# A change to a kernel

A Trainium2 kernel in raw Bass. Each change is traced through the code before it is run; then its result is given, and at the end why.

## The reference

~~~python
import numpy as np
import jax
import jax.numpy as jnp
def _softmax(x, axis=-1):
    return jax.nn.softmax(x, axis=axis)
def _gelu(x):
    return jax.nn.gelu(x, approximate=True)
def _silu(x):
    return jax.nn.silu(x)
def _sigmoid(x):
    return jax.nn.sigmoid(x)
def _layernorm(x, axis=-1, eps=1e-05):
    m = jnp.mean(x, axis=axis, keepdims=True)
    v = jnp.var(x, axis=axis, keepdims=True)
    return (x - m) / jnp.sqrt(v + eps)
def _scatter_add(tgt, idx, src, axis=0):
    return tgt.at[idx].add(src)
def _segment_sum(src, seg, n):
    return jax.ops.segment_sum(src, seg, n)
kernel_name = 'mk_gnn_preln_d2_gnn_r8_f19c20'
def setup_inputs(seed: int=0):
    np.random.seed(seed)
    _w = jnp.asarray
    def _rec_inputs():
        import jax
        import jax.numpy as jnp
        _gk = jax.random.key(seed)
        x = -0.000202 + 1 * jax.random.normal(jax.random.fold_in(_gk, 1), (6250, 128), jnp.float32)
        _s = jax.random.randint(jax.random.fold_in(_gk, 2), (100000,), 0, 6250, jnp.int32)
        _d = jax.random.randint(jax.random.fold_in(_gk, 3), (100000,), 0, 6250, jnp.int32)
        _loop = jnp.arange(6250, dtype=jnp.int32)
        src = jnp.concatenate([_s, _d, _loop])
        dst = jnp.concatenate([_d, _s, _loop])
        _o = jnp.argsort(dst, stable=True)
        src = src[_o]
        dst = dst[_o]
        edge_attr_64 = 0.000189758 + 1.00013 * jax.random.normal(jax.random.fold_in(_gk, 12), (206250, 64), jnp.float32)
        return (x, src, dst, edge_attr_64)
    x, src, dst, edge_attr_64 = _rec_inputs()
    def _L0_gnn_setup():
        import jax, jax.numpy as jnp
        import numpy as np
        N, E, IN, HID = (6250, 200000, 128, 128)
        def _gcn(x, W, b, src, dst, norm):
            h = x @ W
            msg = h[src] * norm[:, None]
            out = jax.ops.segment_sum(msg, dst, num_segments=N)
            return out + b
        key = jax.random.key(seed)
        k0, k1, k2, k3 = jax.random.split(key, 4)
        x = jax.random.normal(k0, (N, IN), dtype=jnp.float32)
        edges = jax.random.randint(k1, (2, E), 0, N, dtype=jnp.int64)
        W1 = jax.random.normal(k2, (IN, HID), dtype=jnp.float32) * (1.0 / np.sqrt(IN))
        b1 = jnp.zeros((HID,), jnp.float32)
        W2 = jax.random.normal(k3, (HID, IN), dtype=jnp.float32) * (1.0 / np.sqrt(HID))
        b2 = jnp.zeros((IN,), jnp.float32)
        return {'x': x, 'edges': edges, 'W1': W1, 'b1': b1, 'W2': W2, 'b2': b2}
    _L0_gnn_all = _L0_gnn_setup()
    _L0_gnn_in = {k: v for k, v in _L0_gnn_all.items() if k in ('W1', 'b1', 'W2', 'b2')}
    del _L0_gnn_all
    def _L1_gnn_setup():
        import jax, jax.numpy as jnp
        import numpy as np
        N_NODES = 6250
        N_EDGES = 100000
        N_GRAPHS = 64
        NEG_SLOPE = 0.01
        def leaky_relu(x):
            return jnp.where(x >= 0, x, NEG_SLOPE * x)
        key = jax.random.key(seed)
        ks = jax.random.split(key, 10)
        x = jax.random.normal(ks[0], (N_NODES, 128), dtype=jnp.float32)
        edge_index = jax.random.randint(ks[1], (2, N_EDGES), 0, N_NODES, dtype=jnp.int64)
        edge_attr = jax.random.normal(ks[2], (N_EDGES, 64), dtype=jnp.float32)
        u = jax.random.normal(ks[3], (N_GRAPHS, 64), dtype=jnp.float32)
        batch = jnp.sort(jax.random.randint(ks[4], (N_NODES,), 0, N_GRAPHS, dtype=jnp.int64))
        s1 = 1.0 / np.sqrt(256)
        w1 = jax.random.uniform(ks[5], (256, 256), jnp.float32, -s1, s1)
        b1 = jnp.zeros((256,), jnp.float32)
        w2 = jax.random.uniform(ks[6], (256, 256), jnp.float32, -s1, s1)
        b2 = jnp.zeros((256,), jnp.float32)
        w3 = jax.random.uniform(ks[7], (256, 128), jnp.float32, -s1, s1)
        b3 = jnp.zeros((128,), jnp.float32)
        return {'x': x, 'edge_index': edge_index, 'edge_attr': edge_attr, 'u': u, 'batch': batch, 'w1': w1, 'b1': b1, 'w2': w2, 'b2': b2, 'w3': w3, 'b3': b3}
    _L1_gnn_all = _L1_gnn_setup()
    _L1_gnn_in = {k: v for k, v in _L1_gnn_all.items() if k in ('u', 'w1', 'b1', 'w2', 'b2', 'w3', 'b3')}
    del _L1_gnn_all
    return {'x': x, 'src': src, 'dst': dst, 'edge_attr_64': edge_attr_64, 'L0_gnn_W1': _L0_gnn_in['W1'], 'L0_gnn_b1': _L0_gnn_in['b1'], 'L0_gnn_W2': _L0_gnn_in['W2'], 'L0_gnn_b2': _L0_gnn_in['b2'], 'L1_gnn_u': _L1_gnn_in['u'], 'L1_gnn_w1': _L1_gnn_in['w1'], 'L1_gnn_b1': _L1_gnn_in['b1'], 'L1_gnn_w2': _L1_gnn_in['w2'], 'L1_gnn_b2': _L1_gnn_in['b2'], 'L1_gnn_w3': _L1_gnn_in['w3'], 'L1_gnn_b3': _L1_gnn_in['b3']}
def reference(x, src, dst, edge_attr_64, L0_gnn_W1, L0_gnn_b1, L0_gnn_W2, L0_gnn_b2, L1_gnn_u, L1_gnn_w1, L1_gnn_b1, L1_gnn_w2, L1_gnn_b2, L1_gnn_w3, L1_gnn_b3):
    import jax
    import jax.numpy as jnp
    def _L0_gnn_ref(x, edges, W1, b1, W2, b2):
        import jax, jax.numpy as jnp
        import numpy as np
        N, E, IN, HID = (6250, 200000, 128, 128)
        def _gcn(x, W, b, src, dst, norm):
            h = x @ W
            msg = h[src] * norm[:, None]
            out = jax.ops.segment_sum(msg, dst, num_segments=N)
            return out + b
        self_loop = jnp.arange(N, dtype=edges.dtype)
        src = jnp.concatenate([edges[0], self_loop])
        dst = jnp.concatenate([edges[1], self_loop])
        deg = jax.ops.segment_sum(jnp.ones_like(dst, dtype=x.dtype), dst, num_segments=N)
        dis = jax.lax.rsqrt(jnp.maximum(deg, 1.0))
        norm = dis[src] * dis[dst]
        h = jax.nn.relu(_gcn(x, W1, b1, src, dst, norm))
        h = jax.nn.relu(_gcn(h, W2, b2, src, dst, norm))
        return (x + h) * 0.5
    def _L1_gnn_ref(x, edge_index, edge_attr, u, batch, w1, b1, w2, b2, w3, b3):
        import jax, jax.numpy as jnp
        import numpy as np
        N_NODES = 6250
        N_EDGES = 100000
        N_GRAPHS = 64
        NEG_SLOPE = 0.01
        def leaky_relu(x):
            return jnp.where(x >= 0, x, NEG_SLOPE * x)
        col = edge_index[1]
        agg = jax.ops.segment_sum(edge_attr, col, num_segments=x.shape[0])
        h = jnp.concatenate([x, agg, u[batch]], axis=1)
        h = leaky_relu(h @ w1 + b1)
        h = leaky_relu(h @ w2 + b2)
        return h @ w3 + b3
    edge_index = jnp.stack([src, dst])
    batch0 = jnp.zeros((6250,), jnp.int32)
    h = jnp.maximum(_layernorm(x, axis=-1), 0.0)
    x = x + _L0_gnn_ref(h, edge_index, L0_gnn_W1, L0_gnn_b1, L0_gnn_W2, L0_gnn_b2)
    h = jnp.maximum(_layernorm(x, axis=-1), 0.0)
    x = x + _L1_gnn_ref(h, edge_index, edge_attr_64, L1_gnn_u, batch0, L1_gnn_w1, L1_gnn_b1, L1_gnn_w2, L1_gnn_b2, L1_gnn_w3, L1_gnn_b3)
    return x
_drawn_inputs = setup_inputs
def setup_inputs(seed=0):
    import zlib
    import numpy as np
    out = dict(_drawn_inputs(seed))
    spreads = {'L0_gnn_b1': (0.0, 0.579),
     'L0_gnn_b2': (0.0, 0.332),
     'L1_gnn_b1': (0.0, 0.652),
     'L1_gnn_b2': (0.0, 0.1),
     'L1_gnn_b3': (0.0, 0.1)}
    factors = {}
    for name, (base, spread) in spreads.items():
        noise = np.random.default_rng([zlib.crc32(name.encode()), seed]).standard_normal(out[name].shape)
        drawn = base * np.exp(spread * noise) if base else spread * noise
        out[name] = jnp.asarray(drawn.astype(out[name].dtype))
    for name, factor in factors.items():
        out[name] = (out[name] * factor).astype(out[name].dtype)
    return out
~~~

## The kernel

This version passes the check below. Parts that the changes do not touch are left out, as marked.

~~~python
from contextlib import ExitStack
import concourse.bass as bass
from concourse import mybir
ALU = mybir.AluOpType
ACT = mybir.ActivationFunctionType
AX = mybir.AxisListType
F32 = mybir.dt.float32
F16 = mybir.dt.float16
I32 = mybir.dt.int32
I16 = mybir.dt.int16
P = 128
N, F = 6250, 128
E = 206250
# ... lines 14 to 45 stand in the diff
            return ctx.enter_context(nc.sbuf_tensor(name, shape, dt))
        def ps(name, shape, ctx):
            return ctx.enter_context(nc.psum_tensor(name, shape, F32))
        def sem(name, ctx=top):
            return ctx.enter_context(nc.semaphore(name))
        def scratch(name, shape, dt):
            return nc.dram_tensor(name, shape, dt, kind="Internal").ap()
# ... lines 53 to 59 stand in the diff
        adj_d = scratch("adj_d", (P, HI, NP), F16)
        agg_d = scratch("agg_d", (EF, NP), F32)
# ... lines 62 to 73 stand in the diff
        class Chain:
            def __init__(self, eng, s):
                self.eng, self.s, self.n = eng, s, 0
            def step(self, ins):
                self.n += 1
                ins.then_inc(self.s, 1)
            def wait(self):
                self.eng.wait_ge(self.s, self.n)
            def link(self, ins):
                self.step(ins)
                self.wait()
# ... lines 85 to 88 left out
        def gate(eng, s, value):
            eng.wait_ge(s, value)
            eng.sem_inc(s_gate, 1)
# ... lines 92 to 118 left out
        with ExitStack() as ph:
            src_i = sb("src_i", [EPR, EPC], I32, ph)
            dst_i = sb("dst_i", [EPR, EPC], I32, ph)
# ... lines 122 to 128 stand in the diff
            heads_i = sb("heads_i", [1, NSR], I16, ph)
            heads = sb("heads", [1, NSR], F32, ph)
# ... lines 131 to 135 left out
            row_i = sb("row_i", [P, HI], I32, ph)
            firstT = sb("firstT", [HI, P], F32, ph)
            nextT = sb("nextT", [HI, P], F32, ph)
# ... lines 139 to 148 stand in the diff
            m, r, w, y = (sb(f"ln1_{n}", [P, HI], F32, ph) for n in "mrwy")
# ... lines 150 to 155 stand in the diff
            s_pads = sem("s_pads", ph)
            s_stored = sem("s_stored", ph)
# ... lines 158 to 163 left out
            s_firstT = sem("s_firstT", ph)
            s_first_d = sem("s_first_d", ph)
# ... lines 166 to 171 stand in the diff
            s_pad = sem("s_pad1", ph)
            s_x = sem("s_x1", ph)
# ... lines 174 to 176 left out
            block = ph.enter_context(nc.Block())
            @block.sync
            def _(sp):
                sp.dma_start(dst_i[:, :], dst.rearrange("(p c) -> p c", p=EPR)).then_inc(s_edges, 16)
                sp.dma_start(src_i[:, :], src.rearrange("(p c) -> p c", p=EPR)).then_inc(s_edges, 16)
                sp.wait_ge(s_pad, 1)
                load_nodes(sp, h, s_x)
                sp.wait_ge(s_codes, 1)
                sp.dma_start(dst_d[0:E].rearrange("(p c) -> p c", p=EPR), dst16[:, :]).then_inc(s_stored, 16)
                sp.wait_ge(s_pads, 2)
                sp.dma_start(dst_d[E:EP].rearrange("(p c) -> p c", p=P), dstpad[:, :]).then_inc(s_stored, 16)
                sp.wait_ge(s_stored, 32)
                with nc.allow_non_contiguous_dma(reason="one element of each row, once"):
                    sp.dma_start(heads_i[:, :], dst_d[0:NSR * SR].rearrange("(a r c) -> a r c", a=1, c=SR)[:, :, 0]
                                 ).then_inc(s_heads, 16)
# ... lines 192 to 212 stand in the diff
                               allow_small_or_imprecise_dtypes=True).then_inc(s_iota, 1)
                nc.gpsimd.iota(tgt[:, :], [[P, HI]], base=0, channel_multiplier=1,
# ... lines 215 to 230 stand in the diff
                    if k % SB == 0:
                        pool.wait_ge(s_rows_i, k // SB + 1)
                    nc.gpsimd.indirect_dma_start(
                        out=rows[:, k, :], out_offset=None,
                        in_=dst_d[0:NSR * SR].rearrange("(r c) -> r c", c=SR),
                        in_offset=bass.IndirectOffsetOnAxis(ap=row_i[:, k:k + 1], axis=0)).then_inc(s_rows[k // SB], 16)
            @block.vector
            def _(dve):
# ... lines 239 to 248 left out
                nc.vector.scalar_tensor_tensor(out=ql[:, :, 0], in0=dst_i[:, :], scalar=float(HI), in1=hi_i[:, :],
                                               op0=ALU.mult, op1=ALU.add).then_inc(s_codes, 1)
# ... lines 251 to 265 left out
                def act_root():
                    ch.link(nc.vector.tensor_copy(w[:, :], m[:, :]))
                    dve.sem_inc(s_lnvar, 1)
# ... lines 269 to 272 left out
                for k in range(HI):
# ... lines 274 to 276 left out
                    ch.step(nc.vector.tensor_scalar(cmp[:, k % 4, :], rows[:, k, :], tgt[:, k:k + 1], None,
                                                    ALU.is_lt, ALU.add, accum_out=cnt2[:, k:k + 1]))
                ch.wait()
                nc.vector.scalar_tensor_tensor(out=cnt[:, :], in0=cnt[:, :], scalar=float(SR), in1=cnt2[:, :],
# ... lines 281 to 296 stand in the diff
                ch.link(nc.vector.tensor_copy(rounds_i[:, :], rnd[:, :]))
                dve.wait_ge(s_root, 1)
                inverse_root(ch, disT[:, :], rootT[:, :], nextT[:, :], tmpT[:, :])
# ... lines 300 to 303 left out
            def _(act):
                act.wait_ge(s_lnvar, 1)
                nc.scalar.activation(r[:, :], m[:, :], ACT.Sqrt).then_inc(s_lnroot, 1)
                act.wait_ge(s_var, 1)
                nc.scalar.activation(rootT[:, :], nextT[:, :], ACT.Sqrt).then_inc(s_root, 1)
            @block.tensor
            def _(pe):
                pe.wait_ge(s_iota, 9)
                pe.wait_ge(s_heads_f, 1)
                nc.tensor.matmul(heads_p[:, 0:NSR], ones[:, :], heads[:, :], start=True, stop=True
# ... lines 314 to 319 stand in the diff
            AU = 7
# ... lines 321 to 323 left out
            hot = sb("ahot", [P, AU, AC, GN], F32, ph)
# ... lines 325 to 328 left out
            want = sb("want", [P, NG], F32, ph)
# ... lines 330 to 356 left out
            def _(pool):
# ... lines 358 to 364 left out
                nc.gpsimd.tensor_scalar(sdis[:, :], dis[:, :], SC1, 0.0, ALU.mult, ALU.add).then_inc(s_sdis, 1)
# ... lines 366 to 371 left out
            def _(act):
                for i, (k, n) in enumerate(BATCH):
# ... lines 374 to 376 left out
                    nc.scalar.copy(hT[:, i % 2, 0:n * P], tp[:, 0:n * P]).then_inc(s_kept, 1)
# ... lines 378 to 380 left out
                nc.scalar.copy(g_hi[:, :, :], t[:, :, :]).then_inc(s_hi, 1)
# ... lines 382 to 384 left out
            def _(sp):
                rounds = attr_rounds(sp)
                with sp.Fori(0, rounds) as r:
                    gate(sp, s_off, r + 1)
                    with sp.Fori(0, NG // AU) as i:
                        for k in range(AU):
                            at = sp.value_load(at_i[0:1, bass.ds(AU * i + k, 1)], min_val=0, max_val=E - ASLOTS)
                            sp.wait_ge(s_summed, (r * (NG // AU) + i) * AU + (k + 1))
# ... lines 393 to 398 left out
                sp.wait_ge(s_done, rounds)
# ... lines 400 to 402 left out
            def _(pe):
                rounds = attr_rounds(pe)
                pe.sem_inc(s_summed, AU)
                for i, (k, n) in enumerate(BATCH):
                    if i >= 1:
                        pe.wait_ge(s_kept, i)
                    for c in range(n):
                        ins = nc.tensor.transpose(tp[:, c * P:(c + 1) * P], h[:, k + c, :], ident[:, :])
                    ins.then_inc(s_turned, 1)
                with pe.Fori(0, rounds) as r:
                    with pe.Fori(0, NG // AU) as i:
                        for k in range(AU):
                            pe.wait_ge(s_loaded[k], (r * (NG // AU) + i + 1) * 32)
                            pe.wait_ge(s_hot, (r * (NG // AU) + i) * AU + (k + 1))
                            pe.wait_ge(s_added, (r * (NG // AU) + i) * AU + (k + 1))
                            for c in range(AC):
                                ins = nc.tensor.matmul(agg_p[k][:, :], rows[:, k, c, :], hot[:, k, c, :],
                                                       start=(c == 0), stop=(c == AC - 1))
                            ins.then_inc(s_summed, 1)
            @block.vector
            def _(dve):
# ... lines 424 to 430 stand in the diff
                    nc.vector.tensor_tensor(agg[:, bass.ds(g * GN, GN)], agg[:, bass.ds(g * GN, GN)],
                                            agg_p[k][:, :], ALU.add).then_inc(s_added, 1)
                def hot_group(r, i, k):
                    n = (r * (NG // AU) + i) * AU + k
                    g = AU * i + k
                    dve.wait_ge(s_loaded[k], (r * (NG // AU) + i + 1) * 32)
# ... lines 437 to 440 left out
                    nc.vector.scalar_tensor_tensor(out=arel[:, k, 1, :], in0=adst[:, k, :],
                                                   scalar=gbase[:, bass.ds(g, 1)], in1=arel[:, k, 0, :],
                                                   op0=ALU.add, op1=ALU.add).then_inc(s_dve, 1)
                    dve.wait_ge(s_dve, 2 * n + 3)
                    nc.vector.tensor_tensor(hot[:, k, :, :], iota_n[:, :].unsqueeze(1).to_broadcast([P, AC, GN]),
                                            arel[:, k, 1, :].unsqueeze(2).to_broadcast([P, AC, GN]),
                                            ALU.is_equal).then_inc(s_hot, 1)
                LAG = 3
                with dve.Fori(0, rounds) as r:
# ... lines 450 to 470 left out
                    gate(dve, s_done, r + 1)
        operand_ctx.close()
        def load_rounds(eng):
# ... lines 474 to 491 stand in the diff
                evicted = sem(f"evicted{layer}", ph)
                saved = sem(f"saved{layer}", ph)
                dense_done = sem(f"dense_done{layer}", ph)
                taken = sem(f"taken{layer}", ph)
                zeroed = sem(f"zeroed{layer}", ph)
                block = ph.enter_context(nc.Block())
                def either(eng, build):
                    rounds = load_rounds(eng)
                    if layer == 1:
                        build(eng, rounds)
                    else:
                        with eng.If(rounds > 1):
# ... lines 504 to 565 stand in the diff
                        nc.vector.tensor_tensor(
                            total[:, bass.ds(b * BN, BN)], total[:, bass.ds(b * BN, BN)],
                            dense_p[:, bass.ds(b % 2, 1), 0:BN].rearrange("p b n -> p (b n)"), ALU.add
# ... lines 569 to 619 stand in the diff
                    filler = g_hi[:, 0:BN // P + 1, :].rearrange("p h f -> p (h f)")[:, 0:BN]
                    def open_block(r, b):
                        gate(pe, evicted, r * NW + b * (BG * GW) + (BG * GW + 4))
                        gate(pe, taken, r * NB + b + 1)
                        nc.tensor.matmul(bank(b), zeros[:, :], filler, start=True, stop=False)
                    def multiply(b, j, k):
                        part = adj[:, bass.ds(b % 2, 1), bass.ds(j * HG + k, 1), :].rearrange("p b h n -> p (b h n)")
                        for g in (g_hi, g_lo):
                            nc.tensor.matmul(bank(b), g[:, bass.ds(j * HG + k, 1), :].rearrange("p h f -> p (h f)"),
                                             part, start=False, stop=False)
                    def close_block(b):
                        nc.tensor.matmul(bank(b), zeros[:, :], filler, start=False, stop=True
# ... lines 632 to 651 stand in the diff
                                    multiply(NB - 1, j, k)
                            close_block(NB - 1)
                    either(pe, build)
        def first_layer_end(total):
            with ExitStack() as ph:
# ... lines 657 to 661 left out
                mx = sb("mx1", [P, NB], F32, ph)
                m1 = sb("m1", [P, 1], F32, ph)
                sdis = sb("sdis2", [P, HI], F32, ph)
                node = sb("node", [P, HI, F], F32, ph)
# ... lines 666 to 679 left out
                block = ph.enter_context(nc.Block())
                @block.sync
                def _(sp):
                    sp.dma_start(disb[:, :], dis_d.rearrange("(a n) -> a n", a=1).to_broadcast([P, NP])
                                 ).then_inc(s_cur, 16)
                    sp.dma_start(cur[:, :], hT_d).then_inc(s_cur, 16)
                    sp.dma_start(W_sb[:, :], W1).then_inc(s_w, 16)
                    with nc.allow_non_contiguous_dma(reason="a bias, one element per partition"):
                        sp.dma_start(b_sb[:, :], b1.rearrange("(p a) -> p a", a=1)).then_inc(s_w, 16)
                    sp.wait_ge(s_hn, NB)
                    sp.dma_start(h1T_d, hn[:, :]).then_inc(s_out, 16)
                    sp.wait_ge(s_out, 16)
                @block.gpsimd
                def _(pool):
                    pool.wait_ge(s_max, 1)
                    nc.gpsimd.partition_all_reduce(m1[:, :], m1[:, :], P, bass.bass_isa.ReduceOp.max
                                                   ).then_inc(s_all, 1)
# ... lines 697 to 733 left out
                def _(act):
                    act.wait_ge(s_w, 32)
                    for c in range(NB):
                        act.wait_ge(s_lin, c + 1)
                        nc.scalar.activation(hn[:, c * BN:(c + 1) * BN], lin_p[:, c % 2, 0:BN], ACT.Relu,
                                             bias=b_sb[:, 0:1]).then_inc(s_hn, 1)
                    for i, (k, n) in enumerate(BATCH):
                        act.wait_ge(s_node, i + 1)
                        nc.scalar.copy(g_hi[:, k:k + n, :], node[:, k:k + n, :]).then_inc(s_hi, 1)
# ... lines 743 to 918 left out
                            def link(ins):
                                step[0] += 1
                                ins.then_inc(s_chain, 1)
                                dve.wait_ge(s_chain, c * CHAIN + step[0])
# ... lines 923 to 1099 left out
                def _(sp):
                    with sp.If(load_rounds(sp) > 1):
                        sp.dma_start(total_d, total[:, :]).then_inc(s_total, 16)
                        sp.wait_ge(s_total, 16)
                    with sp.Else():
                        sp.sem_inc(s_gate, 1)
# ... lines 1106 to 1130 left out
~~~

## The check

Each version is built for the chip and then run in the instruction-level simulator with its race detector on. The run must end, and the outputs must be finite and agree with the reference within bounds. A version can fail by a data race, a semaphore race, a deadlock, NaN or inf, wrong values, a read of memory that it has not written, or a refusal by the build. The simulator fills memory that was never written with NaN and refuses most reads of bytes that still belong to an earlier tile.

## Change 1, to the kernel above

~~~diff
--- before.py
+++ after.py
@@ -14,32 +14,39 @@
 HI = -(-N // P)
 NP = HI * P
 TAIL = N - (HI - 1) * P
-WN = 8
+PN = 2
+MV = PN * HI
+WP = 4
+WN = WP * PN
 NW = NP // WN
-WC = 3
-WSLOTS = WC * P
-MV = WN * HI
 GW = 8
+UW = 4
+UP = UW * WP
+GU = GW // UW
 GN = GW * WN
 NG = NW // GW
 BG = 7
 NB = NG // BG
 BN = BG * GN
 HG = HI // BG
+BP = BN // PN
+TP = BP // 2
+NT2 = 2 * NB
 AC = 19
 ASLOTS = AC * P
 EF = 64
 EPR, EPC = 125, 1650
-PADC = 1622
+PADC = 2
 EP = E + P * PADC
 SB = 7
 SR = 512
 NSR = -(-E // SR)
 BIG = 8192.0
+FAR = 1e6
 SC1 = 4096.0
 TOP = 16384.0
 EPS = 1e-5
-ROUNDS = -(-E // WSLOTS) + 1
+ROUNDS = -(-E // P) + 1
 def build(nc, x, src, dst, attr, W1, b1, W2, b2, u, w1, c1, w2, c2, w3, c3, out):
     with ExitStack() as top:
         def sb(name, shape, dt, ctx=top):
@@ -53,7 +60,7 @@
         ql_d = scratch("ql_d", (EP, 2), F32)
         dst_d = scratch("dst_d", (EP,), I16)
         first_d = scratch("first_d", (NP + P,), F32)
-        win_d = scratch("win_d", (NW + WN,), F32)
+        group_d = scratch("group_d", (NG + 2,), F32)
         dis_d = scratch("dis_d", (NP,), F32)
         hT_d = scratch("hT_d", (F, NP), F32)
         h1T_d = scratch("h1T_d", (F, NP), F32)
@@ -62,12 +69,12 @@
         ident = sb("ident", [P, P], F32)
         ones = sb("ones", [1, P], F32)
         dis = sb("dis", [P, HI], F32)
-        winf = sb("winf", [P, NW + WN], F32)
-        win_i = sb("win_i", [1, NW], I32)
+        gstart = sb("gstart", [P, NG + 2], F32)
+        pstart = sb("pstart", [TP, NT2], F32)
+        pcode = sb("pcode", [TP, NT2], F32)
         rounds_i = sb("rounds_i", [1, 2], I32)
         iota_mv = sb("iota_mv", [P, MV], F16)
-        iota_lo = sb("iota_lo", [P, P, WC], F16)
-        wcode = sb("wcode", [P, NW], F32)
+        iota_lo = sb("iota_lo", [P, P], F16)
         g_hi = sb("g_hi", [P, HI, F], F16)
         g_lo = sb("g_lo", [P, HI, F], F16)
         inv = sb("inv", [P, 1], F32)
@@ -122,7 +129,7 @@
             hi_i = sb("hi_i", [EPR, EPC], I32, ph)
             ql = sb("ql", [EPR, EPC, 2], F32, ph)
             dst16 = sb("dst16", [EPR, EPC], I16, ph)
-            qlpad = sb("qlpad", [P, PADC], F32, ph)
+            qlpad = sb("qlpad", [P, PADC * 2], F32, ph)
             dstpad = sb("dstpad", [P, PADC], I16, ph)
             rel = sb("rel", [P, P], F32, ph)
             tgt = sb("tgt", [P, HI], F32, ph)
@@ -139,10 +146,11 @@
             disT = sb("disT", [HI, P], F32, ph)
             rootT = sb("rootT", [HI, P], F32, ph)
             tmpT = sb("tmpT", [HI, P], F32, ph)
-            winT = sb("winT", [HI, P // WN], F32, ph)
+            groupT = sb("groupT", [HI, P // GN], F32, ph)
+            pairT = sb("pairT", [HI, P // PN], F32, ph)
+            mxT = sb("mxT", [HI, 1], F32, ph)
             endc = sb("endc", [1, P], F32, ph)
             cap = sb("cap", [1, 2, ROUNDS], F32, ph)
-            len_w = sb("len_w", [1, NW], F32, ph)
             len_g = sb("len_g", [1, NG], F32, ph)
             mx = sb("mx", [1, 2], F32, ph)
             rnd = sb("rnd", [1, 2], F32, ph)
@@ -150,6 +158,7 @@
             heads_p = ps("heads_p", [P, 512], ph)
             firstT_p = ps("firstT_p", [HI, P], ph)
             dis_p = ps("dis_p", [P, HI], ph)
+            mx_p = ps("mx_p", [1, HI], ph)
             s_edges = sem("s_edges", ph)
             s_iota = sem("s_iota", ph)
             s_codes = sem("s_codes", ph)
@@ -166,6 +175,8 @@
             s_next = sem("s_next", ph)
             s_root = sem("s_root", ph)
             s_var = sem("s_var", ph)
+            s_mxT = sem("s_mxT", ph)
+            s_mx_p = sem("s_mx_p", ph)
             s_disT = sem("s_disT", ph)
             s_dis_p = sem("s_dis_p", ph)
             s_dve = sem("s_dve", ph)
@@ -192,21 +203,23 @@
                 sp.wait_ge(s_codes, 2)
                 sp.dma_start(ql_d[0:E, :].rearrange("(p c) t -> p (c t)", p=EPR),
                              ql[:, :, :].rearrange("p c t -> p (c t)")).then_inc(s_stored, 16)
-                for half in range(2):
-                    sp.dma_start(ql_d[E:EP, :].rearrange("(q p c) t -> q p (c t)", q=2, p=P)[half],
-                                 qlpad[:, :]).then_inc(s_stored, 16)
+                sp.dma_start(ql_d[E:EP, :].rearrange("(p c) t -> p (c t)", p=P), qlpad[:, :]).then_inc(s_stored, 16)
                 sp.wait_ge(s_firstT, 1)
                 sp.dma_start(first_d[0:NP].rearrange("(p c) -> p c", p=HI), firstT[:, :]).then_inc(s_first_d, 16)
                 sp.dma_start(first_d[NP:NP + P].rearrange("(a c) -> a c", a=1), endc[:, :]).then_inc(s_first_d, 16)
-                sp.dma_start(win_d[0:NW].rearrange("(p c) -> p c", p=HI), winT[:, :]).then_inc(s_first_d, 16)
-                sp.dma_start(win_d[NW:NW + WN].rearrange("(a c) -> a c", a=1), endc[:, 0:WN]).then_inc(s_first_d, 16)
+                sp.dma_start(group_d[0:NG].rearrange("(p c) -> p c", p=HI), groupT[:, :]).then_inc(s_first_d, 16)
+                sp.dma_start(group_d[NG:NG + 2].rearrange("(a c) -> a c", a=1), endc[:, 0:2]).then_inc(s_first_d, 16)
                 sp.wait_ge(s_first_d, 64)
                 sp.dma_start(nextT[:, :], first_d[1:NP + 1].rearrange("(p c) -> p c", p=HI)).then_inc(s_next, 16)
-                sp.dma_start(winf[:, :], win_d.rearrange("(a c) -> a c", a=1).to_broadcast([P, NW + WN])
+                sp.dma_start(gstart[:, :], group_d.rearrange("(a c) -> a c", a=1).to_broadcast([P, NG + 2])
                              ).then_inc(s_next, 16)
+                with nc.allow_non_contiguous_dma(reason="every other node's first edge, once"):
+                    sp.dma_start(pstart[:, :], first_d[0:NP].rearrange("(b p t) -> p b t", p=TP, t=PN)[:, :, 0]
+                                 ).then_inc(s_next, 16)
                 sp.wait_ge(s_disT, 1)
                 sp.dma_start(dis_d.rearrange("(p c) -> p c", p=HI), rootT[:, :]).then_inc(s_stored, 16)
-                sp.wait_ge(s_stored, 96)
+                sp.wait_ge(s_next, 48)
+                sp.wait_ge(s_stored, 80)
             @block.gpsimd
             def _(pool):
                 nc.gpsimd.iota(rel[:, :], [[1, P]], base=0, channel_multiplier=-1,
@@ -215,16 +228,16 @@
                                allow_small_or_imprecise_dtypes=True).then_inc(s_iota, 1)
                 nc.gpsimd.iota(iota_mv[:, :], [[1, MV]], base=0, channel_multiplier=0,
                                allow_small_or_imprecise_dtypes=True).then_inc(s_iota, 1)
-                nc.gpsimd.iota(iota_lo[:, :, :], [[1, P], [0, WC]], base=0, channel_multiplier=0,
+                nc.gpsimd.iota(iota_lo[:, :], [[1, P]], base=0, channel_multiplier=0,
                                allow_small_or_imprecise_dtypes=True).then_inc(s_iota, 1)
                 nc.gpsimd.memset(ones[:, :], 1.0).then_inc(s_iota, 1)
                 nc.gpsimd.memset(dstpad[:, :], int(BIG)).then_inc(s_pads, 1)
-                nc.gpsimd.memset(qlpad[:, :], -1.0).then_inc(s_pads, 1)
-                nc.gpsimd.iota(cap[:, 0, :], [[WSLOTS, ROUNDS]], base=0, channel_multiplier=0,
+                nc.gpsimd.memset(qlpad[:, :], FAR).then_inc(s_pads, 1)
+                nc.gpsimd.iota(cap[:, 0, :], [[P, ROUNDS]], base=0, channel_multiplier=0,
                                allow_small_or_imprecise_dtypes=True).then_inc(s_iota, 1)
                 nc.gpsimd.iota(cap[:, 1, :], [[ASLOTS, ROUNDS]], base=0, channel_multiplier=0,
                                allow_small_or_imprecise_dtypes=True).then_inc(s_iota, 1)
-                nc.gpsimd.iota(wcode[:, :], [[MV, NW]], base=0, channel_multiplier=0,
+                nc.gpsimd.iota(pcode[:, :], [[MV * TP, NT2]], base=0, channel_multiplier=MV,
                                allow_small_or_imprecise_dtypes=True).then_inc(s_iota, 1)
                 nc.gpsimd.memset(endc[:, :], float(E)).then_inc(s_iota, 1)
                 for k in range(HI):
@@ -281,16 +294,16 @@
                                                op0=ALU.mult, op1=ALU.add).then_inc(s_first, 1)
                 dve.wait_ge(s_firstT_p, 1)
                 ch.link(nc.vector.tensor_copy(firstT[:, :], firstT_p[:, :]))
-                nc.vector.tensor_copy(winT[:, :], firstT[:, 0:P:WN]).then_inc(s_firstT, 1)
-                dve.wait_ge(s_next, 32)
+                nc.vector.tensor_copy(groupT[:, :], firstT[:, 0:P:GN]).then_inc(s_firstT, 1)
+                dve.wait_ge(s_next, 48)
+                ch.link(nc.vector.tensor_tensor(pairT[:, :], nextT[:, PN - 1:P:PN], firstT[:, 0:P:PN], ALU.subtract))
+                nc.vector.tensor_reduce(mxT[:, :], pairT[:, :], AX.X, ALU.max).then_inc(s_mxT, 1)
                 ch.link(nc.vector.tensor_tensor(nextT[:, :], nextT[:, :], firstT[:, :], ALU.subtract))
                 nc.vector.tensor_scalar(nextT[:, :], nextT[:, :], 1.0, 1.0, ALU.add, ALU.max).then_inc(s_var, 1)
-                nc.vector.tensor_copy(win_i[:, :], winf[0:1, 0:NW])
-                ch.step(nc.vector.tensor_tensor(len_w[:, :], winf[0:1, 1:NW + 1], winf[0:1, 0:NW], ALU.subtract))
-                ch.link(nc.vector.tensor_tensor(len_g[:, :], winf[0:1, GW:NW + GW:GW], winf[0:1, 0:NW:GW],
-                                                ALU.subtract))
-                ch.step(nc.vector.tensor_reduce(mx[:, 0:1], len_w[:, :], AX.X, ALU.max))
-                ch.link(nc.vector.tensor_reduce(mx[:, 1:2], len_g[:, :], AX.X, ALU.max))
+                ch.link(nc.vector.tensor_tensor(len_g[:, :], gstart[0:1, 1:NG + 1], gstart[0:1, 0:NG], ALU.subtract))
+                ch.step(nc.vector.tensor_reduce(mx[:, 1:2], len_g[:, :], AX.X, ALU.max))
+                dve.wait_ge(s_mx_p, 1)
+                ch.link(nc.vector.tensor_reduce(mx[:, 0:1], mx_p[:, :], AX.X, ALU.max))
                 for k in range(2):
                     ch.link(nc.vector.tensor_scalar(cap[:, k, :], cap[:, k, :], mx[:, k:k + 1], None, ALU.is_lt,
                                                     ALU.add, accum_out=rnd[:, k:k + 1]))
@@ -314,6 +327,8 @@
                                  ).then_inc(s_heads_p, 1)
                 pe.wait_ge(s_first, 1)
                 nc.tensor.transpose(firstT_p[:, :], cnt[:, :], ident[:, :]).then_inc(s_firstT_p, 1)
+                pe.wait_ge(s_mxT, 1)
+                nc.tensor.transpose(mx_p[:, :], mxT[:, :], ident[0:HI, 0:HI]).then_inc(s_mx_p, 1)
                 pe.wait_ge(s_disT, 1)
                 nc.tensor.transpose(dis_p[:, :], rootT[:, :], ident[0:HI, 0:HI]).then_inc(s_dis_p, 1)
         with ExitStack() as ph:
@@ -424,7 +439,7 @@
                 ch = Chain(dve, s_dve)
                 dve.sem_inc(s_added, AU)
                 dve.wait_ge(s_const, 4)
-                ch.link(nc.vector.tensor_copy(want[:, :], winf[:, 0:NW:GW]))
+                ch.link(nc.vector.tensor_copy(want[:, :], gstart[:, 0:NG]))
                 rounds = attr_rounds(dve)
                 def add_group(n, g, k):
                     dve.wait_ge(s_summed, n + (AU + 1))
@@ -474,18 +489,22 @@
             return eng.value_load(rounds_i[0:1, 0:1], min_val=1, max_val=ROUNDS)
         def aggregate(layer, total):
             with ExitStack() as ph:
-                RING = BG
-                slots = sb(f"slots{layer}", [P, RING, GW, WC, 2], F32, ph)
-                code = sb(f"code{layer}", [P, RING, GW, WC], F32, ph)
-                lo = sb(f"lo{layer}", [P, RING, GW, WC], F16, ph)
-                mv = sb(f"mv{layer}", [P, GW, WC, MV], F16, ph)
-                st = sb(f"st{layer}", [P, GW, P, WC], F16, ph)
+                start = sb(f"start{layer}", [TP, NT2], F32, ph)
+                start_i = sb(f"start_i{layer}", [TP, 2, 2], I32, ph)
+                ql = sb(f"ql{layer}", [TP, 2, 2, P, 2], F32, ph)
+                code = sb(f"code{layer}", [P, 2, 2, BP, 2], F16, ph)
+                mv = sb(f"mv{layer}", [P, GU, UP, MV], F16, ph)
+                st = sb(f"st{layer}", [P, GU, UP, P], F16, ph)
                 adj = sb(f"adj{layer}", [P, 2, HI, BN], F16, ph)
                 zeros = sb(f"zeros{layer}", [P, P], F16, ph)
                 win_p = ps(f"win_p{layer}", [P, 4, 512], ph)
                 dense_p = ps(f"dense_p{layer}", [P, 2, 512], ph)
-                s_slots = [sem(f"s_slots{layer}_{h}", ph) for h in range(2)]
-                slots_ready = sem(f"slots_ready{layer}", ph)
+                code_p = ps(f"code_p{layer}", [P, 2, 2, TP], ph)
+                fetched = [sem(f"fetched{layer}_{h}", ph) for h in range(2)]
+                s_start = sem(f"s_start{layer}", ph)
+                indices = sem(f"indices{layer}", ph)
+                relative = sem(f"relative{layer}", ph)
+                turned = sem(f"turned{layer}", ph)
                 codes_ready = sem(f"codes_ready{layer}", ph)
                 hot_ready = sem(f"hot_ready{layer}", ph)
                 built = sem(f"built{layer}", ph)
@@ -504,62 +523,58 @@
                             build(eng, rounds)
                         with eng.Else():
                             eng.sem_inc(s_gate, 1)
-                @block.sync
-                def _(sp):
-                    def build(sp, rounds):
-                        sp.sem_inc(s_slots[1], 16)
-                        with sp.Fori(0, rounds) as r:
-                            with sp.Fori(0, NG // 2) as i:
-                                for h in range(2):
-                                    g = 2 * i + h
-                                    _, at = nc.values_load_multi_w_load_instructions(
-                                        win_i[0:1, bass.ds(g * GW, GW)], engines=(sp.engine,), min_val=0, max_val=E)
-                                    sp.wait_ge(codes_ready, (r * NG + g) * 2 + 2)
-                                    for k in range(GW):
-                                        sp.dma_start(
-                                            slots[:, bass.ds(g % RING, 1), k, :, :].rearrange("p a c t -> p (a c t)"),
-                                            ql_d[bass.ds(at[k] + r * WSLOTS, WSLOTS), :]
-                                            .rearrange("(p c) t -> p (c t)", p=P)).then_inc(s_slots[h], 16)
-                                    gate(sp, s_slots[1 - h],
-                                         (r * (NG // 2) + i) * (16 * GW) + (16 if h == 0 else 16 * GW))
-                                    sp.sem_inc(slots_ready, 1)
-                        gate(sp, s_slots[1], rounds * (NG // 2 * 16 * GW) + 16)
-                        sp.sem_inc(slots_ready, 1)
-                    either(sp, build)
                 @block.gpsimd
                 def _(pool):
                     nc.gpsimd.memset(zeros[:, :], 0.0).then_inc(zeroed, 1)
+                    def fetch(r, i, h):
+                        gate(pool, turned, r * NB + i * 2 + (h + 1))
+                        nc.gpsimd.tensor_copy(start_i[:, h, :], start[:, bass.ds(i * 4 + 2 * h, 2)]
+                                              ).then_inc(indices, 1)
+                        gate(pool, indices, r * NB + i * 2 + (h + 1))
+                        for k in range(2):
+                            nc.gpsimd.indirect_dma_start(
+                                out=ql[:, h, k, :, :].rearrange("p s t -> p (s t)"), out_offset=None, in_=ql_d,
+                                in_offset=bass.IndirectOffsetOnAxis(
+                                    ap=start_i[:, h, k:k + 1], axis=0)).then_inc(fetched[h], 16)
+                    def subtract(r, i, h):
+                        gate(pool, fetched[h], r * (NB // 2 * 32) + i * 32 + 32)
+                        nc.gpsimd.tensor_tensor(
+                            ql[:, h, :, :, 0], ql[:, h, :, :, 0],
+                            pcode[:, bass.ds(i * 4 + 2 * h, 2)].unsqueeze(2).to_broadcast([TP, 2, P]), ALU.subtract
+                        ).then_inc(relative, 1)
                     def build(pool, rounds):
-                        pool.sem_inc(codes_ready, 2 * RING)
+                        nc.gpsimd.tensor_copy(start[:, :], pstart[:, :]).then_inc(s_start, 1)
                         with pool.Fori(0, rounds) as r:
-                            with pool.Fori(0, NG) as g:
-                                gate(pool, slots_ready, r * NG + g + 2)
-                                gate(pool, hot_ready, (r * NG + g) * GW + GW)
-                                nc.gpsimd.tensor_tensor(
-                                    code[:, bass.ds(g % RING, 1), :, :].rearrange("p a w c -> p (a w) c"),
-                                    slots[:, bass.ds(g % RING, 1), :, :, 0].rearrange("p a w c -> p (a w) c"),
-                                    wcode[:, bass.ds(g * GW, GW)].unsqueeze(2).to_broadcast([P, GW, WC]),
-                                    ALU.subtract).then_inc(codes_ready, 1)
-                                nc.gpsimd.tensor_copy(
-                                    lo[:, bass.ds(g % RING, 1), :, :].rearrange("p a w c -> p (a w) c"),
-                                    slots[:, bass.ds(g % RING, 1), :, :, 1].rearrange("p a w c -> p (a w) c")
-                                ).then_inc(codes_ready, 1)
+                            gate(pool, s_start, r + 1)
+                            fetch(r, 0, 0)
+                            with pool.Fori(0, NB // 2 - 1) as i:
+                                fetch(r, i, 1)
+                                subtract(r, i, 0)
+                                fetch(r, i + 1, 0)
+                                subtract(r, i, 1)
+                            fetch(r, NB // 2 - 1, 1)
+                            for h in range(2):
+                                subtract(r, NB // 2 - 1, h)
+                            nc.gpsimd.tensor_scalar(start[:, :], start[:, :], float(P), float(E), ALU.add, ALU.min
+                                                    ).then_inc(s_start, 1)
                     either(pool, build)
                 @block.vector
                 def _(dve):
                     nc.vector.memset(total[:, :], 0.0).then_inc(zeroed, 1)
                     gate(dve, zeroed, 2)
-                    def group(r, g):
-                        n = r * NW + g * GW
-                        gate(dve, codes_ready, (r * NG + g) * 2 + (2 * RING + 2))
-                        for k in range(GW):
-                            dve.wait_ge(built, n + (k + 1))
-                            nc.vector.tensor_tensor(
-                                st[:, k, :, :], iota_lo[:, :, :],
-                                lo[:, bass.ds(g % RING, 1), k, :].to_broadcast([P, P, WC]), ALU.is_equal)
-                            for c in range(WC):
-                                ins = nc.vector.tensor_scalar(mv[:, k, c, :], iota_mv[:, :],
-                                                              code[:, bass.ds(g % RING, 1), k, c], None, ALU.is_equal)
+                    def group(r, b, j):
+                        n = r * NW + b * (BG * GW) + j * GW
+                        gate(dve, codes_ready, r * NB + b + 2)
+                        for u in range(GU):
+                            pairs = bass.ds(j * (GU * UP) + u * UP, UP)
+                            dve.wait_ge(built, n + (u + 1) * UW)
+                            for hot, iota, t, width in ((st, iota_lo, 1, P), (mv, iota_mv, 0, MV)):
+                                ins = nc.vector.tensor_tensor(
+                                    hot[:, u, :, :].rearrange("p w (n t) -> p w n t", t=2),
+                                    iota[:, :].rearrange("p (n t) -> p n t", t=2).unsqueeze(1)
+                                    .to_broadcast([P, UP, width // 2, 2]),
+                                    code[:, bass.ds(b % 2, 1), t, pairs, :].rearrange("p a w t -> p (a w) t")
+                                    .unsqueeze(2).to_broadcast([P, UP, width // 2, 2]), ALU.is_equal)
                             ins.then_inc(hot_ready, 1)
                     def add_block(r, b):
                         dve.wait_ge(dense_done, r * NB + b + 2)
@@ -569,51 +584,75 @@
                         ).then_inc(taken, 1)
                     def build(dve, rounds):
                         dve.sem_inc(taken, 2)
-                        dve.sem_inc(hot_ready, RING * GW)
                         with dve.Fori(0, rounds) as r:
-                            with dve.Fori(0, 2 * BG) as g:
-                                group(r, g)
+                            with dve.Fori(0, 2) as b:
+                                with dve.Fori(0, BG) as j:
+                                    group(r, b, j)
                             with dve.Fori(2, NB) as b:
-                                group(r, b * BG)
+                                group(r, b, 0)
                                 add_block(r, b - 2)
                                 with dve.Fori(1, BG) as j:
-                                    group(r, b * BG + j)
+                                    group(r, b, j)
                             add_block(r, NB - 2)
                             add_block(r, NB - 1)
                     either(dve, build)
                 @block.scalar
                 def _(act):
+                    def take_codes(r, b):
+                        gate(act, turned, r * NB + b + 3)
+                        gate(act, hot_ready, (r * NB + b) * (BG * GU) + 1)
+                        nc.scalar.copy(
+                            code[:, bass.ds(b % 2, 1), :, :, :].rearrange("p a t w d -> p (a t w) d"),
+                            code_p[:, :, :, :].rearrange("p t k w -> p (t k w)").unsqueeze(2)
+                            .to_broadcast([P, 2 * BP, 2])).then_inc(codes_ready, 1)
+                    def evict_block(r, b):
+                        with act.Fori(0, BG) as j:
+                            for k in range(GW):
+                                gate(act, built, r * NW + b * (BG * GW) + j * GW + (GW + k + 1))
+                                nc.scalar.copy(
+                                    adj[:, bass.ds(b % 2, 1), :, bass.ds(j * GN + k * WN, WN)]
+                                    .rearrange("p b h d -> p d (b h)"),
+                                    win_p[:, k % 4, 0:WP * MV].rearrange("p (d h) -> p d h", d=WN)
+                                ).then_inc(evicted, 1)
+                        if layer == 1:
+                            gate(act, saved, (r * NB + b) * 16 + 16)
+                            gate(act, evicted, r * NW + b * (BG * GW) + (BG * GW + 4))
+                            act.dma_start(adj_d[:, :, bass.ds(b * BN, BN)],
+                                          adj[:, bass.ds(b % 2, 1), :, :].rearrange("p b h n -> p (b h) n")
+                                          ).then_inc(saved, 16)
                     def build(act, rounds):
                         act.sem_inc(evicted, 4)
                         act.sem_inc(saved, 16)
+                        act.sem_inc(hot_ready, 2 * BG * GU)
+                        act.sem_inc(codes_ready, 1)
                         with act.Fori(0, rounds) as r:
-                            with act.Fori(0, NB) as b:
-                                with act.Fori(0, BG) as j:
-                                    for k in range(GW):
-                                        gate(act, built, r * NW + b * (BG * GW) + j * GW + (GW + k + 1))
-                                        nc.scalar.copy(
-                                            adj[:, bass.ds(b % 2, 1), :, bass.ds(j * GN + k * WN, WN)]
-                                            .rearrange("p b h d -> p d (b h)"),
-                                            win_p[:, k % 4, 0:MV].rearrange("p (d h) -> p d h", d=WN)
-                                        ).then_inc(evicted, 1)
-                                if layer == 1:
-                                    gate(act, saved, (r * NB + b) * 16 + 16)
-                                    gate(act, evicted, r * NW + b * (BG * GW) + (BG * GW + 4))
-                                    act.dma_start(adj_d[:, :, bass.ds(b * BN, BN)],
-                                                  adj[:, bass.ds(b % 2, 1), :, :].rearrange("p b h n -> p (b h) n")
-                                                  ).then_inc(saved, 16)
+                            take_codes(r, 0)
+                            with act.Fori(0, NB - 1) as b:
+                                take_codes(r, b + 1)
+                                evict_block(r, b)
+                            evict_block(r, NB - 1)
                         if layer == 1:
                             gate(act, saved, rounds * (NB * 16) + 16)
                     either(act, build)
                 @block.tensor
                 def _(pe):
+                    def turn_codes(r, b, h):
+                        gate(pe, relative, r * NB + b + 1)
+                        gate(pe, codes_ready, r * NB + b + 1)
+                        for k in range(2):
+                            for t in range(2):
+                                ins = nc.tensor.transpose(code_p[:, t, k, :],
+                                                            ql[:, h, k, :, t], ident[0:TP, 0:TP])
+                        ins.then_inc(turned, 1)
                     def build_window(r, i, k):
                         n = r * NW + i * GW + (k + 1)
-                        pe.wait_ge(hot_ready, n + RING * GW)
+                        if k % UW == 0:
+                            pe.wait_ge(hot_ready, (r * NG + i) * GU + (k // UW + 1 + 2 * BG * GU))
                         pe.wait_ge(evicted, n)
-                        for c in range(WC):
-                            ins = nc.tensor.matmul(win_p[:, k % 4, 0:MV], st[:, k, :, c], mv[:, k, c, :],
-                                                   start=(c == 0), stop=(c == WC - 1))
+                        for c in range(WP):
+                            pair = k % UW * WP + c
+                            ins = nc.tensor.matmul(win_p[:, k % 4, c * MV:(c + 1) * MV], st[:, k // UW, pair, :],
+                                                   mv[:, k // UW, pair, :], start=True, stop=True)
                         ins.then_inc(built, 1)
                     def bank(b):
                         return dense_p[:, bass.ds(b % 2, 1), 0:BN].rearrange("p b n -> p (b n)")
@@ -632,20 +671,28 @@
                                          ).then_inc(dense_done, 1)
                     def build(pe, rounds):
                         pe.sem_inc(built, GW)
+                        pe.sem_inc(turned, 2)
                         pe.sem_inc(dense_done, 1)
                         gate(pe, zeroed, 2)
+                        def build_and_multiply(r, b):
+                            open_block(r, b - 1)
+                            with pe.Fori(0, BG) as j:
+                                for k in range(GW):
+                                    build_window(r, b * BG + j, k)
+                                    if k < HG:
+                                        multiply(b - 1, j, k)
+                            close_block(b - 1)
                         with pe.Fori(0, rounds) as r:
+                            turn_codes(r, 0, 0)
+                            turn_codes(r, 1, 1)
                             with pe.Fori(0, BG) as j:
                                 for k in range(GW):
                                     build_window(r, j, k)
-                            with pe.Fori(1, NB) as b:
-                                open_block(r, b - 1)
-                                with pe.Fori(0, BG) as j:
-                                    for k in range(GW):
-                                        build_window(r, b * BG + j, k)
-                                        if k < HG:
-                                            multiply(b - 1, j, k)
-                                close_block(b - 1)
+                            with pe.Fori(0, NB // 2 - 1) as i:
+                                for h in range(2):
+                                    turn_codes(r, i * 2 + (2 + h), h)
+                                    build_and_multiply(r, i * 2 + (1 + h))
+                            build_and_multiply(r, NB - 1)
                             open_block(r, NB - 1)
                             with pe.Fori(0, BG) as j:
                                 for k in range(HG):
~~~

### Trace

1. Hunks in order.
   - Constants: PN=2, MV=98, WP=4, WN=8, UW=4, UP=16, GU=2, BP=224, TP=112, NT2=28, PADC=2, FAR=1e6, ROUNDS=1613.
   - Tables: `win_d`, `winf`, `win_i`, `wcode` become `group_d`, `gstart`, `pstart`, `pcode`; `iota_lo` loses an axis.
   - Setup tiles: `qlpad`, `groupT`, `pairT`, `mxT`, PSUM `mx_p`, semaphores `s_mxT`, `s_mx_p`.
   - SP stores and loads: pad, group and pair starts; `s_stored` 80, `s_next` 48.
   - Pool iotas and memsets: FAR pads, `pcode`.
   - DVE: pair and group maxima. PE: a transpose of `mxT`.
   - Attribute phase: `want` reads `gstart`.
   - `aggregate`: the sync loads go; Pool gathers `ql`, PE transposes it to `code_p`, ACT copies it to fp16 `code`, DVE builds one-hots per unit, PE issues four one-pass matmuls per window.

2. Pad sizes. EP = 206250 + 256 = 206506. `qlpad` [128,4] fills 512 floats, exactly `ql_d[E:EP]`. NSR*SR = 403*512 = 206336, inside EP. A gather at the clamped start E reads through E+127, which is written. That closes the bounds.

3. SP counts. `s_stored`: dst, dst pad, ql, ql pad, dis: 5*16 = 80. `s_first_d`: four stores = 64. `s_next`: three loads = 48, awaited by DVE before `pairT`. `group_d` takes 49*2 = 98 entries plus two of `endc`. `pstart[p,b]` is node 224b+2p, the first node of pair 112b+p. The iotas and memsets on `s_iota` are replaced one for one, so 9 holds.

4. Are the rounds right? `pairT` is next of the odd node minus first of the even node, linked before `nextT` is changed in place. PE turns [49,1] into [1,49], `s_mx_p` gates the reduce, and its link also waits for `mx[:,1:2]`. Counting 128j < mx gives ceil(mx/128). If `mx_p` shares a bank with `firstT_p`, PE waits `s_mxT`, after DVE has read `firstT_p`, and the next PE write waits `s_disT`, after the `mx_p` read.

5. Gather handshake, r=0. PE adds 2 to `turned`. Block b waits `turned >= b+1`: b=0 needs 1, b=1 needs 2, b=2 needs 3, which is the transpose of block 0, the last user of the same `ql` half. b=13 needs 14, the transpose of block 11. `fetched[h]` has one pair of DMAs in flight and is awaited at 32, 64, ..., 224, so only full sums pass. `start_i` is rewritten only after that gather was consumed. In the next round b=0 needs 15, the transpose of block 12. `start` is updated after the last `indices` gate, and `s_start` orders the next round.

6. `code_p`. PE needs `codes_ready >= b+1`; ACT presets 1 and adds one per take, so block b waits for take b-1. ACT waits `turned >= b+3`, the transpose of b. The tile is 2*2*112*4 = 1792 bytes, in the bank after six others. Four transposes with nothing accumulated do no harm to each other.

7. Does ACT overwrite `code[b%2]` while DVE reads it? The gate `(r*NB + b)*(BG*GU)+1` for b=2 is 29, only one unit of block 0 past the preset 28. That alone is too weak. But `turned >= 5` needs PE's transpose of block 2, issued after windows of block 0, each of which waited for its `hot_ready`, up to 42. So all DVE reads of block 0 are complete. For b=13, turn 13 follows the build of block 11. The hazard closes through `turned`.

8. `hot_ready` now has ACT's 28 and DVE's ones. Can PE be met by a wrong mixture? DVE's first increment needs `codes_ready >= 2`, and ACT passes `hot_ready >= 1` after its own preset before that copy. The preset precedes every DVE increment.

9. Hot buffers. DVE unit u of group j waits `built >= n+4(u+1)`, preset 8: j=0 gets 4, 8; j=1 gets 12, 16, meaning that the unit's previous four windows are done. PE waits `(r*NG+i)*2 + k//4 + 29`: 29 and 30 first, 224 last (i=97). Win banks: window w waits `evicted >= w+1`, preset 4. Correct.

10. Deadlock. PE: turn 0, turn 1, windows 0, turn 2, build 1, ..., turn 13, build 12, build 13. ACT: take 0, take 1, evict 0, take 2, evict 1, ..., take 13, evict 12, evict 13. Take b+1 needs turn b+1, which precedes build b. Open 0 needs evicted 60, reached in evict 0. DVE group (2,0) needs take 2, available after turn 2. No cycle.

11. `adj`. Windows of block b are built after `close_block(b-2)`. The Trainium skill's tensor page has matmuls complete in program order, so `built` orders the reuse.

12. Arithmetic. `pcode` = 98*(112*col+p). A real edge gives 0..97 relative to its pair, later edges at least 98, exact in fp16 below 2048. Window columns c*98+(0 or 49)+h equal d*49+h for d in 0..7; 392 columns fit a bank. `st` and `mv` views match in shape: [P,16,n,2].

13. Indirect source row is 2 floats, destination row 256. The index coefficient is 2 and the run is contiguous. Whether the builder accepts it the printed lines do not settle; the values intended are right.

14. SBUF: old slots, code, lo, mv, st cost 27312 bytes per partition, the new set about 22272. Space shrinks.

15. Range of the pads. Nodes 6250 to 6271 start at E, so block 13 always gathers pads of 1e6. Channel 0 becomes 1e6 - pcode, at least 1e6 - 98*3135 = 692770; channel 1 stays 1e6. PSUM is fp32, finite. Then `nc.scalar.copy(code..., code_p...)` writes F16, whose largest finite value is 65504. Both become inf. The old kernel kept `code` in F32 and put -1 in `lo`, so no inf arose there. Comparison with an iota would give 0, so sums stay finite, yet inf stands in a tile on the way, on every schedule. The Trainium skill does not say that this conversion saturates.

16. Weighing: orderings, counts and indices close. What is left is the inf that the fp16 copy makes for the last block, certain in every run, harmless to the sums. Inf on the way is the forecast failure, with a real chance that only the finite outputs count and the version passes.

Verdict before the run: it produces NaN or inf (chance of passing: 52 in 100).

### Result

The version produced NaN or inf.

~~~text
NonfiniteError: code1 has 187392 nonfinite elements, 71.484375%
~~~

## Trying a fix

Step 15 found it: pads of 1e6 become inf in F16 `code1`. The count agrees: 71.484375% is 1464 of 2048 codes in the last sixteen pairs, 11*128 from node-free pairs plus 56. A repair that keeps `code` in F16 must bound both channels before the narrowing, later rounds included.

~~~diff
--- before.py
+++ after.py
@@ -44,4 +44,5 @@
 BIG = 8192.0
 FAR = 1e6
+NEAR = 1024.0
 SC1 = 4096.0
 TOP = 16384.0
@@ -504,4 +505,5 @@
                 s_start = sem(f"s_start{layer}", ph)
                 indices = sem(f"indices{layer}", ph)
+                near = sem(f"near{layer}", ph)
                 relative = sem(f"relative{layer}", ph)
                 turned = sem(f"turned{layer}", ph)
@@ -542,5 +544,8 @@
                             ql[:, h, :, :, 0], ql[:, h, :, :, 0],
                             pcode[:, bass.ds(i * 4 + 2 * h, 2)].unsqueeze(2).to_broadcast([TP, 2, P]), ALU.subtract
-                        ).then_inc(relative, 1)
+                        ).then_inc(near, 1)
+                        gate(pool, near, r * NB + i * 2 + (h + 1))
+                        nc.gpsimd.tensor_scalar(ql[:, h, :, :, :], ql[:, h, :, :, :], 0.0, NEAR, ALU.add, ALU.min
+                                                ).then_inc(relative, 1)
                     def build(pool, rounds):
                         nc.gpsimd.tensor_copy(start[:, :], pstart[:, :]).then_inc(s_start, 1)
~~~

Both channels now stay at or below 1024, exact in F16 and outside both iotas, while matching codes 0 to 97 and 0 to 127 are unchanged. `near` rises once per block, so its gate orders the subtraction before the clamp, and PE still waits for one `relative` per block. The new risks are one more semaphore per layer and a second fault in the final values, which the stop in the last block may have hidden. A pass is likely. Chance of passing: 85 in 100.

The patched version passed the check.

The run confirms that bounding both channels before the F16 copy is enough here; the patched version was not run on a chip. The patch cures the overflow and adds one Pool pass and one gate per block. The 56 is inferred from the percentage, since no printed line gives the last edge-bearing pair's edge count. Only the whole patch was tested, and the run does not show that later rounds occurred.

## Why change 1 failed

The case turns on fp16 arithmetic: 65504 is the largest finite F16, and under this check a sentinel's magnitude must not exceed it when it is written to an F16 tile that a later comparison reads. Before the change the large code stayed in F32, and the pads were -1, which F16 holds, so the narrow `lo` was safe.

On a chip, by the code, neither inf nor a saturated value equals an iota entry, so the one-hots get 0 and the sums stay right: only the checker objects. That is not run.

The trace in hindsight. The forecast named the right failure, though it still put the chance of passing at 52 in 100. Step 15 decided it, by following the pads into the F16 `code` and naming the last block. Among the counts, the recount gives 98*3135 = 307230, hence 692770; waits of 29 for block 2 in `take_codes` and 224 for the last unit; and 27312 bytes against 22272.

The result settles the doubt in step 16 for this kernel: the inf read from `code1` is refused even though the sums would be finite. Step 13's open doubt about the gather is settled by the patched version, which keeps the same `indirect_dma_start` and passes. The trace did not predict the size of the count. It fits a read of one channel for sixteen pairs, repeated over `width // 2` = 64 by the broadcast in `group`: 16*2*64 = 2048 elements on each of 128 partitions.

To carry over. When a change narrows a tile to F16, or alters the padding that feeds one, carry the sentinel through every operation up to the narrowing and compare its magnitude there with 65504, even if the later comparison would ignore it.
